# A change to a kernel

A Trainium2 kernel in raw Bass. Each change is traced through the code before it is run; then its result is given, and at the end why.

## The inputs

From the reference program:

~~~python
kernel_name = 'mk_perceiver_d1_seqx_r2_cd80c0'
~~~

The reference program's inputs, by name, type and shape:

~~~text
x: float32 [2, 128, 1024]
ctx_1024: float32 [2, 2048, 512]
mask_BxS2_bf1: bool [2, 2048]
L0_xattn_Wq: float32 [1024, 2048]
L0_xattn_Wk: float32 [512, 1024]
L0_xattn_Wv: float32 [512, 1024]
L0_xattn_Wo: float32 [2048, 1024]
L0_attn_mask: int32 [2, 1, 1024]
L0_attn_in_proj_w: float32 [8512, 1024]
L0_attn_conv_w: float32 [4352, 1, 4]
L0_attn_conv_b: float32 [4352]
L0_attn_A_log: float32 [64]
L0_attn_dt_bias: float32 [64]
L0_attn_D: float32 [64]
L0_attn_norm_w: float32 [4096]
L0_attn_out_proj_w: float32 [1024, 4096]
L0_ffn_gate_w: float32 [16, 1024]
L0_ffn_w1: float32 [16, 1408, 1024]
L0_ffn_w2: float32 [16, 1024, 704]
L0_ffn_shared_w1: float32 [2816, 1024]
L0_ffn_shared_w2: float32 [1024, 1408]
~~~

## The kernel

This version passes the check below. Parts that the changes do not touch are left out, as marked.

~~~python
from contextlib import ExitStack
import concourse.bass as bass
from concourse import mybir
ALU = mybir.AluOpType
ACT = mybir.ActivationFunctionType
AX = mybir.AxisListType
F32 = mybir.dt.float32
F32R = mybir.dt.float32r
U8 = mybir.dt.uint8
P = 128
BATCH, SEQ, DM = 2, 128, 1024
KD = DM // P
TOK = BATCH * SEQ
# ... lines 14 to 20 left out
INTER, NST, SSM_H, HP = 4096, 128, 64, 64
XB = INTER // P
# ... lines 23 to 30 left out
HALF = 512
class Chain:
    def __init__(self, eng, sem, base=0):
        self.eng, self.sem, self.base, self.n = eng, sem, base, 0
    def link(self, ins):
        self.n += 1
        ins.then_inc(self.sem, 1)
        self.eng.wait_ge(self.sem, self.base + self.n)
# ... lines 39 to 47 left out
        mm = pe.matmul(out, sl, mh, start=False, stop=last and i == n - 1)
# ... lines 49 to 53 left out
def layernorm_block(nc, sems, round_, t, quads, load_x=None):
    x_in, chain, var_ready, std_ready, xn_ready, turned, hi_written, lo_written = sems
    two, four = 2 * round_, 4 * round_
    with nc.Block() as block:
# ... lines 58 to 63 left out
        def _(dve):
            c = Chain(dve, chain, 5 * round_)
            if load_x is not None:
                dve.wait_ge(x_in, 16 * BATCH)
            c.link(dve.memset(t.eps[:, :], EPS))
            for b in range(BATCH):
                for h in range(2):
                    ins = dve.bn_stats(t.stats[:, b, h, :], t.x_res[:, b, h * HALF:(h + 1) * HALF])
                c.link(ins)
                dve.bn_aggr(t.meanvar[:, b, :], t.stats[:, b, :, :]).then_inc(var_ready, 1)
            for b in range(BATCH):
                dve.wait_ge(std_ready, two + b + 1)
                c.link(dve.reciprocal(t.rstd[:, b:b + 1], t.std[:, b:b + 1]))
                rows, to = (by_quad(t.x_res[:, b, :]), blocks_by_quad(t.xn[:, b, :])) if quads else (t.x_res[:, b, :], t.xn[:, b, :])
                dve.tensor_scalar(to, rows, t.meanvar[:, b, 0:1],
                                  t.rstd[:, b:b + 1], ALU.subtract, ALU.mult).then_inc(xn_ready, 1)
            for b in range(BATCH):
                for g in range(2):
# ... lines 82 to 84 left out
                    at = (slice(None), slice(4 * g, 4 * g + 4), slice(b * SEQ, (b + 1) * SEQ))
# ... lines 86 to 88 left out
        def _(act):
# ... lines 90 to 93 left out
            for b in range(BATCH):
                for g in range(2):
# ... lines 96 to 98 left out
                    act.activation(t.xn_hi[:, 4 * g:4 * g + 4, b * SEQ:(b + 1) * SEQ], bank,
                                   ACT.Copy).then_inc(hi_written, 1)
        @block.tensor
        def _(pe):
            for b in range(BATCH):
                pe.wait_ge(xn_ready, two + b + 1)
                for g in range(2):
                    for k in range(4):
                        at = (4 * g + k) * P
                        mm = pe.transpose(t.bank[2 * b + g][:, k * P:(k + 1) * P],
                                          t.xn[:, b, at:at + P], t.ident[:, :])
                    mm.then_inc(turned, 1)
def attention_block(nc, sem, ctx_in, mask, Wq, Wk, Wv, Wo, t, a):
# ... lines 112 to 127 left out
    chain, max_done, rinv_done = sem("att_chain"), sem("max_done"), sem("rinv_done")
    S = [t.bank[3], t.bank[4]]
    J = [t.bank[5], t.bank[6]]
    PTB = [S[0], S[1], J[1]]
    R = t.bank[7]
# ... lines 133 to 136 left out
    with nc.Block() as block:
        @block.sync
        def _(sp):
            def load_kv(n, g):
                sp.wait_ge(kv_lo, n + 1)
                for i, w in enumerate((Wk, Wv)):
                    src = w.rearrange("(k p) n -> p k n", p=P)[:, :, bass.ds(g * HD, HD)]
                    sp.dma_start(a.kv_nat[:, i, :, :], src).then_inc(kv_loaded, 16)
            def load_wq(n, g, first=False):
# ... lines 146 to 148 left out
                src = Wq.rearrange("(k p) n -> p k n", p=P)[:, :, bass.ds(g * 2 * HD, 2 * HD)]
                sp.dma_start(a.w_nat[:, :].rearrange("p (k n) -> p k n", k=KD), src).then_inc(wq_loaded, 16)
            def load_wo(n, g, last=False):
# ... lines 152 to 155 left out
                src = Wo.rearrange("(m p) n -> p m n", p=P)[:, bass.ds(g * 2, 2), :]
# ... lines 157 to 205 left out
        def _(act):
# ... lines 207 to 248 left out
            def weigh_steps(n, last=False):
# ... lines 250 to 253 left out
                act.activation(a.rb[:, :], R[:, 0:2 * SEQ], ACT.Copy).then_inc(rb_read, 1)
# ... lines 255 to 289 left out
        def _(dve):
            c = Chain(dve, chain)
# ... lines 292 to 308 left out
            def scores(n):
                for j in range(2):
                    for ch in range(CH):
# ... lines 312 to 315 left out
                        dve.tensor_tensor_reduce(out=a.p[:, j, at], in0=S[u % 2][:, :], in1=a.mask_bias[:, at],
                                                 scale=1.0, scalar=LOWEST, op0=ALU.add, op1=ALU.max,
# ... lines 318 to 322 left out
                    dve.tensor_scalar(a.negmax[:, j:j + 1], a.rowmax[:, j:j + 1], -SCALE, None,
                                      ALU.mult).then_inc(negmax_ready, 1)
            def inverse_sum(n, b):
# ... lines 326 to 328 left out
                dve.tensor_scalar(a.rinv[:, :], a.rinv[:, :], a.any_valid[:, b:b + 1], None,
                                  ALU.mult).then_inc(rinv_done, 1)
                dve.wait_ge(rinv_done, 2 * n + 2)
                for j in range(2):
                    dve.tensor_scalar(a.diag[:, j * SEQ:(j + 1) * SEQ], t.ident[:, :], a.rinv[:, j:j + 1],
                                      None, ALU.mult).then_inc(diag_ready, 1)
            def pv_steps(n):
# ... lines 336 to 341 left out
                dve.tensor_tensor(a.ot[:, :], PVB[:, 0:2 * SEQ], a.rb[:, :], ALU.mult).then_inc(ot_ready, 1)
# ... lines 343 to 345 left out
            for b in range(BATCH):
# ... lines 347 to 350 left out
                c.link(dve.tensor_reduce(a.any_valid[:, b:b + 1], a.mask_bias[:, :], AX.X, ALU.max))
                c.link(dve.tensor_scalar(a.mask_bias[:, :], a.mask_bias[:, :], 1.0, -MASKED,
                                         ALU.subtract, ALU.mult))
# ... lines 354 to 374 left out
                for h in range(2):
                    at = slice(h * HALF, (h + 1) * HALF)
                    dve.tensor_tensor(t.x_res[:, b, at], t.bank[h][:, :], t.x_res[:, b, at],
                                      ALU.add).then_inc(out_read, 1)
        @block.tensor
        def _(pe):
# ... lines 381 to 391 left out
            def project_q(n, b):
                pe.wait_ge(wq_lo, n + 2)
                pe.wait_ge(k_lo, CH * n + 4)
                at = slice(b * SEQ, (b + 1) * SEQ)
                for j in range(2):
                    ws = [slice(k * 2 * HD + j * HD, k * 2 * HD + (j + 1) * HD) for k in range(KD)]
                    mm = split3(pe, J[0][:, j * SEQ:(j + 1) * SEQ],
# ... lines 399 to 401 left out
            def project_v(n, first=False, out_before_last_turn=None):
# ... lines 403 to 411 left out
                def turn(c):
# ... lines 413 to 417 left out
                    for r in range(4):
                        mm = pe.transpose(R[:, r * P:(r + 1) * P], a.v_stage[:, c % 2, r * P:(r + 1) * P],
                                          t.ident[:, :])
# ... lines 421 to 428 left out
            def scores(n):
                pe.wait_ge(k_lo, CH * n + CH)
                pe.wait_ge(q_lo, n + 1)
                for j in range(2):
                    for c in range(CH):
# ... lines 434 to 438 left out
                        qs, at = slice(j * SEQ, (j + 1) * SEQ), slice(c * HALF, (c + 1) * HALF)
# ... lines 440 to 442 left out
            def broadcast_inverse(n):
                pe.wait_ge(diag_ready, 2 * n + 2)
                pe.wait_ge(vt_lo, CH * n + CH)
                pe.matmul(R[:, 0:2 * SEQ], t.ones[:, :], a.diag[:, :], start=True, stop=True).then_inc(rb_filled, 1)
            def weigh_values(n):
                def turn(r):
                    if r >= 3:
                        pe.wait_ge(pt_lo, GR * n + r - 1)
                    for q in range(2):
                        for j in range(2):
                            s = (2 * r + q) * P
                            mm = pe.transpose(PTB[r % 3][:, (2 * q + j) * P:(2 * q + j + 1) * P],
                                              a.p[:, j, s:s + P], t.ident[:, :])
                    mm.then_inc(pt_filled, 1)
                def weigh(r):
                    pe.wait_ge(pt_lo, GR * n + r + 2)
                    pairs = [((a.v_hi[:, 2 * r + q, :], a.v_lo[:, 2 * r + q, :]),
                              (a.pt_hi[:, r % 3, q * 2 * SEQ:(q + 1) * 2 * SEQ],
                               a.pt_lo[:, r % 3, q * 2 * SEQ:(q + 1) * 2 * SEQ])) for q in range(2)]
                    return split3(pe, PVB[:, 0:2 * SEQ], pairs, r == 0, r == GR - 1)
# ... lines 463 to 472 left out
            def project_out(n, last):
                pe.wait_ge(wo_lo, n + 3)
                pe.wait_ge(ot_lo, n + 1)
                for j in range(2):
                    at = slice(j * SEQ, (j + 1) * SEQ)
# ... lines 478 to 486 left out
            for b in range(BATCH):
# ... lines 488 to 492 left out
                for i in range(SB):
# ... lines 494 to 501 left out
                    for c in range(KC):
                        mm = pe.transpose(t.bank[2 + i % 4][:, c * P:(c + 1) * P], half[:, c * P:(c + 1) * P],
                                          t.ident[:, :])
# ... lines 505 to 523 left out
def accumulate(pe, t, f, hi, lo, s, last):
    for b in range(BATCH):
        rows = slice(b * SEQ, (b + 1) * SEQ)
        for h in range(2):
            at = slice(h * HALF, (h + 1) * HALF)
            mm = split3(pe, t.bank[2 * b + h][:, :],
                        [((hi[:, rows], lo[:, rows]), (f.w_hi[:, s, 2, at], f.w_lo[:, s, 2, at]))], False, last)
# ... lines 531 to 534 left out
def mixer_head_block(nc, sem, in_proj, conv_w, conv_b, A_log, dt_bias, D, norm_w, t, m):
# ... lines 536 to 539 left out
    projected, copied, conved, tanhed, bc_ready = (sem(f"head_{x}") for x in ("proj", "copied", "conved", "tanhed", "bc"))
    g_filled, zdt_ready, exp_dt, w_ready, ln_dt, a_ready, padded, m_zeroed = (
        sem(f"head_{x}") for x in ("g", "zdt", "expdt", "w", "lndt", "a", "padded", "mzero"))
    chain, dtT_ready = sem("head_chain"), sem("head_dtT")
    BANKS = [0, 1, 2, 3, 4]
    with nc.Block() as block:
        @block.sync
        def _(sp):
# ... lines 548 to 551 left out
            sp.dma_start(m.convb[:, :], conv_b.rearrange("(i p) -> p i", p=P), allow_slow_non_contiguous=True).then_inc(consts, 16)
            sp.dma_start(m.normw[:, :], norm_w.rearrange("(i p) -> p i", p=P), allow_slow_non_contiguous=True).then_inc(consts, 16)
            for j in range(2):
                src = bc(D.rearrange("(a i two) -> a two i", a=1, two=2)[:, j, :], 0, HP)
                sp.dma_start(m.dcol[j * HP:(j + 1) * HP, :], src, allow_slow_non_contiguous=True).then_inc(consts, 16)
# ... lines 557 to 559 left out
        def _(pool):
            pool.memset(m.xpad[:, :, :], 0.0).then_inc(padded, 1)
            pool.memset(m.xdt[:, :, :, :], 0.0).then_inc(m_zeroed, 1)
            pool.memset(m.sumsq[:, :], 0.0).then_inc(m_zeroed, 1)
            pool.wait_ge(m_zeroed, 2)
        @block.scalar
        def _(act):
            for w, n in enumerate((P, P, SSM_H)):
                act.wait_ge(tiles[w], 16)
                act.activation(blocks_by_quad(nat[0:n, w, :]), by_quad(m.head_rows[0:n, w, :]), ACT.Copy).then_inc(arranged, 1)
            for q in range(5):
                act.wait_ge(turned, q + 1)
                w, half = q // 2, q % 2
                act.activation(wh[:, 0, w, half * HALF:(half + 1) * HALF], t.bank[q][:, :],
                               ACT.Copy).then_inc(hi_w, 1)
            act.wait_ge(padded, 1)
            for n in range(2):
                act.wait_ge(projected, n + 1)
                if n:
                    act.wait_ge(conved, 1)
                act.activation(m.xpad[:, :, 3:3 + SEQ], t.bank[5 + n][:, 0:TOK].rearrange("p (b s) -> p b s", b=BATCH),
                               ACT.Copy).then_inc(copied, 1)
                act.wait_ge(conved, n + 1)
                if n:
                    act.wait_ge(bc_ready, 1)
                act.activation(m.th[:, :], m.z[:, :], ACT.Tanh, scale=0.5).then_inc(tanhed, 1)
            act.wait_ge(zdt_ready, 1)
            act.activation(m.e_dt[:, :, :], m.nabs[:, :, :], ACT.Exp).then_inc(exp_dt, 1)
            act.activation(m.ea[:, :], m.alog[:, :], ACT.Exp).then_inc(exp_dt, 1)
            act.wait_ge(w_ready, 1)
            act.activation(m.ln_dt[:, :, :], m.w_dt[:, :, :], ACT.Ln).then_inc(ln_dt, 1)
            act.wait_ge(a_ready, 1)
            act.activation(m.a_hi[:, :, :], m.a[:, :, :], ACT.Copy).then_inc(ln_dt, 1)
        @block.vector
        def _(dve):
            c = Chain(dve, chain)
            for q in range(5):
                dve.wait_ge(hi_w, q + 1)
                w, half = q // 2, q % 2
                at = (slice(None), 0, w, slice(half * HALF, (half + 1) * HALF))
                dve.tensor_tensor(wl[at], t.bank[q][:, :], wh[at].bitcast(F32), ALU.subtract).then_inc(lo_w, 1)
            dve.wait_ge(projected, 3)
            dve.tensor_copy(m.dtT[:, :], t.bank[7][0:SSM_H, 0:TOK]).then_inc(dtT_ready, 1)
            dve.wait_ge(consts, 16 * 7)
            for n in range(2):
# ... lines 605 to 611 stand in the diff
            dve.wait_ge(projected, 4)
            c.link(dve.tensor_tensor(m.zdt[:, :, :], t.bank[1][:, 0:2 * SSM_H].rearrange("p (b h) -> p b h", b=BATCH),
                                     bc(m.dtb[:, :].rearrange("p (a h) -> p a h", a=1), 1, BATCH), ALU.add))
            dve.scalar_tensor_tensor(m.nabs[:, :, :], m.zdt[:, :, :], -1.0, m.zdt[:, :, :], ALU.mult, ALU.min).then_inc(zdt_ready, 1)
            dve.wait_ge(exp_dt, 1)
            dve.tensor_scalar(m.w_dt[:, :, :], m.e_dt[:, :, :], 1.0, None, ALU.add).then_inc(w_ready, 1)
            dve.wait_ge(w_ready, 1)
            c.link(dve.tensor_scalar(m.d_dt[:, :, :], m.w_dt[:, :, :], 1.0, None, ALU.subtract))
            c.link(dve.tensor_scalar(m.is0[:, :, :], m.d_dt[:, :, :], 0.0, None, ALU.is_equal))
            c.link(dve.tensor_tensor(m.d_dt[:, :, :], m.d_dt[:, :, :], m.is0[:, :, :], ALU.add))
            c.link(dve.reciprocal(m.d_dt[:, :, :], m.d_dt[:, :, :]))
            c.link(dve.tensor_tensor(m.d_dt[:, :, :], m.d_dt[:, :, :], m.e_dt[:, :, :], ALU.mult))
            c.link(dve.tensor_tensor(m.is0[:, :, :], m.is0[:, :, :], m.e_dt[:, :, :], ALU.mult))
            dve.wait_ge(ln_dt, 1)
            c.link(dve.tensor_tensor(m.d_dt[:, :, :], m.d_dt[:, :, :], m.ln_dt[:, :, :], ALU.mult))
            c.link(dve.tensor_tensor(m.d_dt[:, :, :], m.d_dt[:, :, :], m.is0[:, :, :], ALU.add))
            c.link(dve.scalar_tensor_tensor(m.zdt[:, :, :], m.zdt[:, :, :], 0.0, m.d_dt[:, :, :], ALU.max, ALU.add))
            dve.tensor_scalar(m.dth[:, :, :], m.zdt[:, :, :], 0.5, None, ALU.mult)
            dve.wait_ge(exp_dt, 2)
            dve.scalar_tensor_tensor(m.a[:, :, :], m.zdt[:, :, :], -1.0,
                                     bc(m.ea[:, :].rearrange("p (a h) -> p a h", a=1), 1, BATCH),
                                     ALU.mult, ALU.mult).then_inc(a_ready, 1)
            dve.wait_ge(ln_dt, 2)
            dve.tensor_tensor(m.a_lo[:, :, :], m.a[:, :, :], m.a_hi[:, :, :].bitcast(F32), ALU.subtract)
            dve.tensor_scalar(m.dcol[:, :], m.dcol[:, :], 0.5, None, ALU.mult)
            c.link(dve.tensor_scalar(m.normw[:, :], m.normw[:, :], 0.5, None, ALU.mult))
            dve.wait_ge(g_filled, 1)
            c.link(dve.scalar_tensor_tensor(m.gm[:, :, :], t.bank[0][:, 0:TOK].rearrange("p (b s) -> p b s", b=BATCH),
                                            0.25, bc(t.tri[:, :].rearrange("p (a l) -> p a l", a=1), 1, BATCH),
                                            ALU.mult, ALU.mult))
        @block.tensor
        def _(pe):
            for w in range(3):
                n = SSM_H if w == 2 else P
                pe.wait_ge(arranged, w + 1)
                for half in range(1 if w == 2 else 2):
                    blocks = KD if w == 2 else 4
                    for r in range(blocks):
                        k = 4 * half + r
                        mm = pe.transpose(t.bank[2 * w + half][:, r * n:(r + 1) * n],
                                          nat[0:n, w, k * P:(k + 1) * P], t.ident[0:n, 0:n])
                    mm.then_inc(turned, 1)
            for w in range(2):
                pe.wait_ge(lo_w, 2 * w + 2)
                ks = [slice(k * P, (k + 1) * P) for k in range(KD)]
                split3(pe, t.bank[5 + w][:, 0:TOK], [((wh[:, 0, w, ks[k]], wl[:, 0, w, ks[k]]),
                                                       (t.xn_hi[:, k, :], t.xn_lo[:, k, :])) for k in range(KD)],
                       True, True).then_inc(projected, 1)
            pe.wait_ge(lo_w, 5)
            hs = [slice(k * SSM_H, (k + 1) * SSM_H) for k in range(KD)]
            split3(pe, t.bank[7][0:SSM_H, 0:TOK],
                   [((wh[:, 0, 2, hs[k]], wl[:, 0, 2, hs[k]]), (t.xn_hi[:, k, :], t.xn_lo[:, k, :]))
                    for k in range(KD)], True, True).then_inc(projected, 1)
            pe.wait_ge(dtT_ready, 1)
            for b in range(BATCH):
                mm = pe.transpose(t.bank[1][:, b * SSM_H:(b + 1) * SSM_H], m.dtT[:, b * SEQ:(b + 1) * SEQ],
                                  t.ident[0:SSM_H, 0:SSM_H])
            mm.then_inc(projected, 1)
            pe.wait_ge(bc_ready, 2)
            for b in range(BATCH):
# ... lines 672 to 688 stand in the diff
    cols_loaded = [sem(f"mix_cols{s}") for s in range(2)]
    turned, hi_rows, lo_x, lo_gate = (sem("mix_" + x) for x in ("turned", "hi", "lox", "logate"))
    cols_turned, hi_cols, lo_cols = (sem("mix_" + x) for x in ("colsturned", "hicols", "locols"))
    x_filled, x_copied, conved, tanh_x, xs_ready = (sem("mix_" + x) for x in ("x", "xcopied", "conved", "tanhx", "xs"))
    xt_filled, xdt_ready, atri_ready, s_filled, exp_done, m_ready = (
        sem("mix_" + x) for x in ("xt", "xdt", "atri", "s", "exp", "m"))
    gate_filled, tanh_g, y_filled, y_ready, ynw_ready, sq_done = (
        sem("mix_" + x) for x in ("gate", "tanhg", "y", "yready", "ynw", "sq"))
    yn_hi, yn_lo, mixed, sum_filled, var_ready, std_ready, rstd_ready = (
        sem("mix_" + x) for x in ("ynhi", "ynlo", "mixed", "sum", "var", "std", "rstd"))
    dchain, pchain = sem("mix_dchain"), sem("mix_pchain")
    STEPS = XB
    W = 2
    CREDIT = 4
    with nc.Block() as block:
        @block.sync
        def _(sp):
            def load_rows(i, w, s):
                for a in range(4):
                    src = in_proj[bass.ds(i * P + (0 if w else INTER), P), a * 2 * P:(a + 1) * 2 * P]
                    sp.dma_start(m.nat[a * Q:(a + 1) * Q, s, w, :].rearrange("p (b h) -> p b h", b=4),
                                 src.rearrange("(b o) h -> o b h", o=Q)).then_inc(rows_loaded[w][s], 16)
            def load_cols(i, s):
                src = out_proj.rearrange("(h p) i -> p h i", p=P)[:, :, bass.ds(i * P, P)]
                sp.dma_start(m.nat_c[:, s, :].rearrange("p (h i) -> p h i", h=KD), src).then_inc(cols_loaded[s], 16)
            def step(i, u):
                sp.wait_ge(turned, 2 * i + 7)
                load_rows(i + 2, 1, u)
                load_cols(i, u)
                load_rows(i + 3, 0, 1 - u)
            load_rows(0, 0, 0)
            load_rows(0, 1, 0)
            load_rows(1, 0, 1)
            load_rows(1, 1, 1)
            sp.wait_ge(turned, CREDIT + 1)
            load_rows(2, 0, 0)
            with sp.Fori(0, STEPS // W - 2) as r:
                for u in range(W):
                    step(r * W + u, u)
            step(STEPS - 4, 0)
            for i in range(STEPS - 3, STEPS):
                sp.wait_ge(turned, min(2 * i + 7, 2 * STEPS + CREDIT))
# ... lines 731 to 734 left out
        def _(pool):
            def scan_weights(i):
                tri = bc(bc(t.tri[:, :].rearrange("p (x y l) -> p x y l", x=1, y=1), 1, BATCH), 2, 2)
                for dst, src in ((m.atri_hi, m.a_hi[:, :, :].bitcast(F32)), (m.atri_lo, m.a_lo[:, :, :])):
                    col = bc(src[:, :, bass.ds(i * 2, 2)].rearrange("p b (j l) -> p b j l", l=1), 3, SEQ)
                    ins = pool.tensor_tensor(dst[:, :].rearrange("p (b j l) -> p b j l", b=BATCH, j=2), tri, col, ALU.mult)
                ins.then_inc(atri_ready, 1)
# ... lines 742 to 745 left out
            def step(i, u, last=False):
# ... lines 747 to 749 left out
                pool.tensor_tensor(m.mt[:, :].rearrange("p (b j l) -> p b j l", b=BATCH, j=2), ev, gm,
                                   ALU.mult).then_inc(m_ready, 1)
# ... lines 752 to 755 left out
                c = Chain(pool, pchain, 2 * i)
                c.link(pool.tensor_tensor(m.yg[:, :], m.y[:, :], m.sg[:, :], ALU.mult))
                c.link(pool.tensor_tensor(m.yg[:, :], m.yg[:, :], m.yg[:, :], ALU.mult))
                pool.tensor_tensor(m.sumsq[:, :], m.sumsq[:, :], m.yg[:, :], ALU.add).then_inc(sq_done, 1)
# ... lines 760 to 769 left out
        def _(act):
# ... lines 771 to 776 left out
            def copy_x(i):
                act.wait_ge(x_filled, i + 1)
                act.wait_ge(conved, i + 1)
                act.activation(m.xpad[:, :, 3:3 + SEQ], XBK[:, 0:TOK].rearrange("p (b s) -> p b s", b=BATCH),
                               ACT.Copy).then_inc(x_copied, 1)
            def tanh_of_x(i):
                act.wait_ge(conved, i + 2)
                act.activation(m.th[:, :], m.z[:, :], ACT.Tanh, scale=0.5).then_inc(tanh_x, 1)
            def step(i, u, last=False, rows=True):
                act.wait_ge(s_filled, i + 1)
                act.activation(m.e[:, :], SBK[:, :], ACT.Exp).then_inc(exp_done, 1)
                act.wait_ge(gate_filled, i + 1)
                act.activation(m.thg[:, :], GBK[:, 0:TOK], ACT.Tanh, scale=0.5).then_inc(tanh_g, 1)
                if not last:
                    hi(i + 1, 1, 1 - u)
                hi_half_cols(i, u, 0)
                if rows:
                    hi(i + 2, 0, u)
                if not last:
                    copy_x(i + 1)
                hi_half_cols(i, u, 1)
                if not last:
                    tanh_of_x(i + 1)
                act.wait_ge(ynw_ready, i + 1)
                act.activation(m.yn_hi[:, u, :], m.ynw[:, :], ACT.Copy).then_inc(yn_hi, 1)
            hi(0, 0, 0)
            hi(0, 1, 0)
            copy_x(0)
            hi(1, 0, 1)
            tanh_of_x(0)
            with act.Fori(0, STEPS // W - 1) as r:
                for u in range(W):
                    step(r * W + u, u)
            step(STEPS - 2, 0, rows=False)
            step(STEPS - 1, 1, last=True, rows=False)
            act.wait_ge(var_ready, 1)
            act.activation(m.std[:, :], m.var[:, :], ACT.Sqrt, bias=t.eps[:, 0:1]).then_inc(std_ready, 1)
        @block.vector
        def _(dve):
            def turn_rows(i, w, s, landed):
                dve.wait_ge(lo_gate if w else lo_x, i + 1)
                dve.wait_ge(rows_loaded[w][s], landed)
                dve.transpose(m.wt[:, w, :].rearrange("p (k b o) -> p b k o", k=KD, b=4),
                              m.nat[:, s, w, :].rearrange("p (b k h) -> p b k h", b=4, k=KD)).then_inc(turned, 1)
            def split_x_rows(i, s):
                dve.wait_ge(hi_rows, 2 * i + 1)
                dve.tensor_tensor(m.w_lo[:, s, 0, :], m.wt[:, 0, :], m.w_hi[:, s, 0, :].bitcast(F32),
                                  ALU.subtract).then_inc(lo_x, 1)
            def split_half_cols(i, s, half):
# ... lines 826 to 838 stand in the diff
                for j in range(2):
                    at = slice(j * HP, (j + 1) * HP)
                    ins = dve.tensor_tensor(
                        m.xdt[:, :, j, at],
                        YBK[:, 0:TOK].rearrange("p (b c) -> p b c", b=BATCH)[:, :, at],
# ... lines 844 to 850 stand in the diff
                dve.wait_ge(tanh_g, i + 1)
                dve.wait_ge(sq_done, i + 1)
                dve.scalar_tensor_tensor(m.sg[:, :], m.thg[:, :], 1.0, GBK[:, 0:TOK], ALU.add, ALU.mult)
                split_half_cols(i, u, 0)
# ... lines 855 to 871 stand in the diff
            dve.sem_inc(conved, 1)
            turn_rows(0, 0, 0, 64)
# ... lines 874 to 881 stand in the diff
            step(STEPS // W - 1, 0, rows=False)
            step(STEPS // W - 1, 1, last=True, rows=False)
            dve.wait_ge(sum_filled, 1)
            dve.tensor_scalar(m.var[:, :], XBK[:, 0:BATCH], 0.25 / INTER, None, ALU.mult).then_inc(var_ready, 1)
            dve.wait_ge(std_ready, 1)
            dve.reciprocal(m.rstd[:, :], m.std[:, :]).then_inc(rstd_ready, 1)
            dve.wait_ge(rstd_ready, 1)
            dve.wait_ge(mixed, 1)
            for b in range(BATCH):
                for h in range(2):
                    at = slice(h * HALF, (h + 1) * HALF)
                    dve.scalar_tensor_tensor(t.x_res[:, b, at], t.bank[2 * b + h][:, :], m.rstd[:, b:b + 1],
                                             t.x_res[:, b, at], ALU.mult, ALU.add)
        @block.tensor
        def _(pe):
            def project_x(i, s):
                pe.wait_ge(lo_x, i + 2)
                project(pe, t, m, XBK[:, 0:TOK], 0, s).then_inc(x_filled, 1)
            def turn_half_cols(i, u, half):
                pe.wait_ge(lo_cols, 2 * i + (half + 2))
                for r in range(4):
                    mm = pe.transpose(SBK[:, r * P:(r + 1) * P],
                                      m.nat_c[:, u, (4 * half + r) * P:(4 * half + r + 1) * P], t.ident[:, :])
                mm.then_inc(cols_turned, 1)
            def sum_products(i, s, last=False):
                pe.wait_ge(lo_cols, 2 * i + 4)
                pe.wait_ge(yn_lo, i + 1)
                mm = accumulate(pe, t, m, m.yn_hi[:, s, :], m.yn_lo[:, s, :], s, last)
                if last:
                    mm.then_inc(mixed, 1)
            def step(r, u, first=False, last=False):
# ... lines 913 to 919 stand in the diff
                pe.matmul(SBK[:, :], t.after[:, :], m.atri_hi[:, :], start=True, stop=False)
                pe.matmul(SBK[:, :], t.after[:, :], m.atri_lo[:, :], start=False, stop=True).then_inc(s_filled, 1)
                pe.wait_ge(lo_gate, i + 2)
                project(pe, t, m, GBK[:, 0:TOK], 1, u).then_inc(gate_filled, 1)
                pe.wait_ge(cols_loaded[u], 16 * r + 16)
                pe.wait_ge(exp_done, i + 1)
                turn_half_cols(i, u, 0)
                if not last:
                    project_x(i + 1, 1 - u)
                turn_half_cols(i, u, 1)
                pe.wait_ge(xdt_ready, i + 1)
                pe.wait_ge(m_ready, i + 1)
                for b in range(BATCH):
                    for j in range(2):
                        at = (2 * b + j) * SEQ
                        mm = pe.matmul(YBK[:, b * SEQ:(b + 1) * SEQ], m.xdt[:, b, j, :], m.mt[:, at:at + SEQ],
                                       start=j == 0, stop=j == 1)
                mm.then_inc(y_filled, 1)
                if not first:
                    sum_products(i - 1, 1 - u)
            pe.sem_inc(cols_turned, CREDIT)
            zero_sums(pe, t)
            project_x(0, 0)
            step(0, 0, first=True)
            step(0, 1)
            with pe.Fori(1, STEPS // W - 1) as r:
                for u in range(W):
                    step(r, u)
            step(STEPS // W - 1, 0)
            step(STEPS // W - 1, 1, last=True)
            sum_products(STEPS - 1, 1, last=True)
            pe.wait_ge(sq_done, STEPS + 1)
            for b in range(BATCH):
                mm = pe.matmul(XBK[:, b:b + 1], m.sumsq[:, b * SEQ:(b + 1) * SEQ], t.ones[:, 0:1],
                               start=True, stop=True)
            mm.then_inc(sum_filled, 1)
def router_block(nc, sem, gate_w, t, r):
    loaded, turned, gw_hi, gw_lo = (sem("rt_" + x) for x in ("loaded", "turned", "hi", "lo"))
    logits_filled, max_ready, exp_done, comb_ready, comb_turned, combT_ready, spread, spread_read = (
        sem("rt_" + x) for x in ("logits", "max", "exp", "comb", "cturned", "cT", "spread", "sread"))
    logitT_ready = sem("rt_logitT")
    sel_steps, ltri_ready, chain = sem("rt_sel"), sem("rt_ltri"), sem("rt_chain")
    TILES = PAIRS
    with nc.Block() as block:
# ... lines 964 to 968 left out
        def _(pool):
# ... lines 970 to 973 left out
            pool.affine_select(out=r.ltri[:, :, :], in_=r.ltri[:, :, :], compare_op=ALU.is_gt, fill=0.0, base=0,
                               pattern=[[1, EXPERTS], [-1, EXPERTS]], channel_multiplier=0).then_inc(ltri_ready, 1)
            for half in range(2):
                view = r.sel[:, :, half * HP:(half + 1) * HP]
                pool.affine_select(out=view, in_=view, compare_op=ALU.not_equal, fill=1.0, base=-half,
# ... lines 979 to 994 left out
        def _(dve):
            c = Chain(dve, chain)
# ... lines 997 to 1002 left out
            c.link(dve.tensor_copy(r.logit[:, :, :], t.bank[2][:, 0:BATCH * EXPERTS].rearrange("p (b e) -> p b e", b=BATCH)))
            c.link(dve.tensor_reduce(r.negmax[:, :], r.logit[:, :, :], AX.X, ALU.max))
            dve.tensor_scalar(r.negmax[:, :], r.negmax[:, :], -1.0, None, ALU.mult).then_inc(max_ready, 1)
            dve.wait_ge(exp_done, 2)
            c.link(dve.reciprocal(r.psum[:, :], r.psum[:, :]))
            dve.wait_ge(ltri_ready, 1)
            for b in range(BATCH):
                c.link(dve.tensor_scalar(r.prob[:, b, :], r.prob[:, b, :], r.psum[:, b:b + 1], None, ALU.mult))
                pj = bc(r.prob[:, b, :].rearrange("p (a j) -> p a j", a=1), 1, EXPERTS)
                pe_ = bc(r.prob[:, b, :].rearrange("p (e a) -> p e a", a=1), 2, EXPERTS)
                c.link(dve.tensor_tensor(r.eq[:, :, :], pj, pe_, ALU.is_equal))
                c.link(dve.tensor_tensor(r.eq[:, :, :], r.eq[:, :, :], r.ltri[:, :, :], ALU.mult))
                c.link(dve.tensor_tensor(r.gt[:, :, :], pj, pe_, ALU.is_gt))
                c.link(dve.tensor_tensor(r.gt[:, :, :], r.gt[:, :, :], r.eq[:, :, :], ALU.add))
                c.link(dve.tensor_reduce(r.rank[:, :], r.gt[:, :, :], AX.X, ALU.add))
                dve.scalar_tensor_tensor(r.weight[:, b, :], r.rank[:, :], TOPK - 0.5, r.prob[:, b, :], ALU.is_lt,
                                         ALU.mult).then_inc(comb_ready, 1)
        @block.tensor
        def _(pe):
            pe.wait_ge(loaded, 64)
            for k in range(KD):
                mm = pe.transpose(t.bank[0][:, k * EXPERTS:(k + 1) * EXPERTS], r.gw[:, k * P:(k + 1) * P],
                                  t.ident[0:EXPERTS, 0:EXPERTS])
# ... lines 1026 to 1036 left out
            for b in range(BATCH):
                mm = pe.transpose(t.bank[2][:, b * EXPERTS:(b + 1) * EXPERTS], r.logitT[:, b * SEQ:(b + 1) * SEQ],
                                  t.ident[0:EXPERTS, 0:EXPERTS])
            mm.then_inc(logits_filled, 1)
            for b in range(BATCH):
                pe.wait_ge(comb_ready, b + 1)
                mm = pe.transpose(t.bank[7][0:EXPERTS, b * SEQ:(b + 1) * SEQ], r.weight[:, b, :], t.ident[:, :])
# ... lines 1044 to 1053 left out
def ffn_block(nc, sem, w1, w2, sw1, sw2, out, t, f, comb):
# ... lines 1055 to 1070 left out
    with nc.Block() as block:
        @block.sync
        def _(sp):
# ... lines 1074 to 1081 left out
            def rows_of(q, j):
                def src(a):
                    return w1.rearrange("e (s o) h -> o (e s) h", s=4)[
                        j * Q:(j + 1) * Q, bass.ds(q * 8, 8), a * 2 * P:(a + 1) * 2 * P]
                return src
            def cols_of(q):
                def src(a, col, n):
                    at = a % 2 * QW + col
                    return w2.rearrange("e (b p) i -> p e b i", p=Q)[
                        :, bass.ds(q * 2 + a // 2, 1), :, at:at + n].rearrange("p e b i -> p (e b) i")
# ... lines 1092 to 1096 left out
            def shared_cols(a, col, n):
                return sw2.rearrange("(b p) i -> p b i", p=Q)[:, :, a * QW + col:a * QW + col + n]
            def pair(q, rows, cols, next_cols):
                for j in range(JB):
                    load_rows(q * JB + j, j, rows(j))
# ... lines 1102 to 1117 left out
        def _(pool):
# ... lines 1119 to 1122 left out
            def pair(q, last=False):
                pool.tensor_copy(f.cw[:, :], comb[:, bass.ds(q, 1), :].rearrange("p a s -> p (a s)")).then_inc(cw_ready, 1)
                pool.wait_ge(cw_ready, q + 1)
                for j in range(JB):
# ... lines 1127 to 1129 left out
                    pool.tensor_tensor(f.sgc[:, :], f.sg[:, :], f.cw[:, :], ALU.mult).then_inc(sgc_ready, 1)
# ... lines 1131 to 1169 left out
        def _(dve):
            def turn_rows(q, j, w, shared=False):
# ... lines 1172 to 1178 left out
                for e in range(2):
                    at = 4 * w + 2 * e if shared else 4 * e + 2 * w
                    ins = dve.transpose(
                        f.wt[:, w, :].rearrange("p (k b o) -> p b k o", k=KD, b=4)[:, 2 * e:2 * e + 2],
                        f.nat[:, slot(j), at:at + 2, :].rearrange("p c (k h) -> p c k h", k=KD))
                ins.then_inc(turned, 1)
# ... lines 1185 to 1194 left out
            def pair(q, last=False, before_last=False):
                for j in range(JB):
# ... lines 1197 to 1202 left out
                    dve.tensor_tensor(f.a[:, :], UBK[:, 0:TOK], f.sgc[:, :], ALU.mult).then_inc(act_ready, 1)
# ... lines 1204 to 1226 left out
            for b in range(BATCH):
                for h in range(2):
                    at = slice(h * HALF, (h + 1) * HALF)
                    dve.tensor_tensor(t.x_res[:, b, at], t.bank[2 * b + h][:, :], t.x_res[:, b, at],
                                      ALU.add).then_inc(y_ready, 1)
# ... lines 1232 to 1257 left out
def program(nc, x, ctx_1024, mask, Wq, Wk, Wv, Wo, in_proj_w, conv_w, conv_b, A_log, dt_bias, D, norm_w,
            out_proj_w, gate_w, w1, w2, shared_w1, shared_w2, out):
    with ExitStack() as whole:
# ... lines 1261 to 1263 left out
            def sb(name, shape, dt=F32):
                return stack.enter_context(nc.sbuf_tensor(prefix + name, shape, dt))
            return sb
        t = Tensors()
        sb = maker(whole, "t_")
# ... lines 1269 to 1271 left out
        t.ident = sb("ident", [P, P])
        t.ones = sb("ones", [P, P])
        t.tri = sb("tri", [P, P])
        t.after = sb("after", [P, P], F32R)
# ... lines 1276 to 1283 left out
        with nc.sbuf_tensor("after_f", [P, P], F32) as after_f, nc.Block() as block:
            @block.gpsimd
            def _(pool):
                pool.memset(t.ident[:, :], 0.0).then_inc(made, 1)
# ... lines 1288 to 1292 left out
                pool.affine_select(out=t.ident[:, :], in_=t.ident[:, :], compare_op=ALU.not_equal, fill=1.0, base=0,
                                   pattern=[[-1, P]], channel_multiplier=1)
                pool.affine_select(out=t.tri[:, :], in_=t.tri[:, :], compare_op=ALU.is_ge, fill=0.0, base=0,
                                   pattern=[[1, P]], channel_multiplier=-1)
                pool.affine_select(out=after_f[:, :], in_=after_f[:, :], compare_op=ALU.is_gt, fill=0.0, base=0,
# ... lines 1298 to 1300 left out
        def layernorm(**kw):
            with ExitStack() as stack:
                t.xn = stack.enter_context(nc.sbuf_tensor(f"ln{len(normed)}_xn", [P, BATCH, DM], F32))
# ... lines 1304 to 1306 left out
        ln_sems = [sem("ln_" + x) for x in ("x_in", "chain", "var", "std", "xn", "turned", "hi", "lo")]
        layernorm(load_x=x)
        with ExitStack() as stack:
# ... lines 1310 to 1318 left out
            a.q_hi = sb("q_hi", [P, 2 * SEQ], F32R)
            a.q_lo = sb("q_lo", [P, 2 * SEQ], F32R)
# ... lines 1321 to 1332 left out
            a.mark = sb("mark", [P, 8])
            a.chunkmax = sb("chunkmax", [P, 8])
            a.rowmax = sb("rowmax", [P, 2])
            a.negmax = sb("negmax", [P, 2])
            a.psum = sb("psum", [P, 2])
            a.rinv = sb("rinv", [P, 2])
            a.diag = sb("diag", [P, 2 * SEQ])
            a.rb = sb("rb", [P, 2 * SEQ])
            a.ot = sb("ot", [P, 2 * SEQ])
            a.ot_hi = sb("ot_hi", [P, 2 * SEQ], F32R)
            a.ot_lo = sb("ot_lo", [P, 2 * SEQ], F32R)
            attention_block(nc, sem, ctx_1024, mask, Wq, Wk, Wv, Wo, t, a)
        layernorm()
        with ExitStack() as stack:
            m = Tensors()
            sb = maker(stack, "m_")
            m.head_rows = sb("head_rows", [P, 3, DM])
            m.head_nat = sb("head_nat", [P, 3, DM])
            m.nat = sb("nat", [P, 2, 2, DM])
            m.nat_c = sb("nat_c", [P, 2, DM])
            m.wt = sb("wt", [P, 2, DM])
            m.w_hi = sb("w_hi", [P, 2, 3, DM], F32R)
            m.w_lo = sb("w_lo", [P, 2, 3, DM], F32R)
            m.convw = sb("convw", [P, XB + 2, 4])
            m.convb = sb("convb", [P, XB + 2])
            m.normw = sb("normw", [P, XB])
            m.dcol = sb("dcol", [P, XB])
            m.dtb = sb("dtb", [P, SSM_H])
            m.alog = sb("alog", [P, SSM_H])
            m.ea = sb("ea", [P, SSM_H])
            m.zdt = sb("zdt", [P, BATCH, SSM_H])
            m.nabs = sb("nabs", [P, BATCH, SSM_H])
            m.e_dt = sb("e_dt", [P, BATCH, SSM_H])
            m.w_dt = sb("w_dt", [P, BATCH, SSM_H])
            m.ln_dt = sb("ln_dt", [P, BATCH, SSM_H])
            m.d_dt = sb("d_dt", [P, BATCH, SSM_H])
            m.is0 = sb("is0", [P, BATCH, SSM_H])
            m.dth = sb("dth", [P, BATCH, SSM_H])
            m.a = sb("a", [P, BATCH, SSM_H])
            m.a_lo = sb("a_lo", [P, BATCH, SSM_H])
            m.a_hi = sb("a_hi", [P, BATCH, SSM_H], F32R)
# ... lines 1374 to 1380 stand in the diff
            m.ynw = sb("ynw", [P, TOK])
            m.yg = sb("yg", [P, TOK])
            m.sumsq = sb("sumsq", [P, TOK])
            m.dtT = sb("dtT", [SSM_H, TOK])
            m.bc = sb("bc", [P, 2, TOK])
            m.gm = sb("gm", [P, BATCH, SEQ])
            m.xdt = sb("xdt", [P, BATCH, 2, P])
            m.atri_hi = sb("atri_hi", [P, HALF], F32R)
            m.atri_lo = sb("atri_lo", [P, HALF], F32R)
            m.e = sb("e", [P, HALF])
            m.mt = sb("mt", [P, HALF])
            m.yn_hi = sb("yn_hi", [P, 2, TOK], F32R)
            m.yn_lo = sb("yn_lo", [P, 2, TOK], F32R)
            m.var = sb("var", [P, BATCH])
            m.std = sb("std", [P, BATCH])
            m.rstd = sb("rstd", [P, BATCH])
            mixer_head_block(nc, sem, in_proj_w, conv_w, conv_b, A_log, dt_bias, D, norm_w, t, m)
            mixer_block(nc, sem, in_proj_w, out_proj_w, t, m)
        layernorm()
        with ExitStack() as stack:
            comb = stack.enter_context(nc.sbuf_tensor("comb", [P, PAIRS + 1, TOK], F32))
            with ExitStack() as inner:
                r = Tensors()
                r.comb = comb
                sb = maker(inner, "r_")
                r.gw = sb("gw", [EXPERTS, DM])
                r.gw_hi = sb("gw_hi", [P, KD * EXPERTS], F32R)
                r.gw_lo = sb("gw_lo", [P, KD * EXPERTS], F32R)
                r.logit = sb("logit", [P, BATCH, EXPERTS])
                r.prob = sb("prob", [P, BATCH, EXPERTS])
                r.weight = sb("weight", [P, BATCH, EXPERTS])
                r.negmax = sb("negmax", [P, BATCH])
                r.psum = sb("psum", [P, BATCH])
                r.ltri = sb("ltri", [P, EXPERTS, EXPERTS])
                r.eq = sb("eq", [P, EXPERTS, EXPERTS])
                r.gt = sb("gt", [P, EXPERTS, EXPERTS])
                r.logitT = sb("logitT", [EXPERTS, TOK])
                r.rank = sb("rank", [P, EXPERTS])
                r.sel = sb("sel", [EXPERTS, PAIRS, P])
                r.combT = sb("combT", [EXPERTS, TOK])
                router_block(nc, sem, gate_w, t, r)
            f = Tensors()
# ... lines 1423 to 1439 left out
def kernel(**inputs):
# ... lines 1441 to 1451 left out
    args.append(nc.dram_tensor("out", (BATCH, SEQ, DM), F32, kind="ExternalOutput").ap())
# ... lines 1453 to 1455 left out
~~~

## The check

Each version is built for the chip and then run in the instruction-level simulator with its race detector on. The run must end, and the outputs must be finite and agree with the reference within bounds. A version can fail by a data race, a semaphore race, a deadlock, NaN or inf, wrong values, a read of memory that it has not written, or a refusal by the build. The simulator fills memory that was never written with NaN and refuses most reads of bytes that still belong to an earlier tile.

## Change 1, to the kernel above

~~~diff
--- before.py
+++ after.py
@@ -605,7 +605,8 @@
                 dve.wait_ge(copied, n + 1)
                 if n:
                     dve.wait_ge(bc_ready, 1)
-                conv(dve, c, m, XB + n, conved)
+                conv(dve, chain, c.n, m, XB + n, conved)
+                c.n += CONV_LINKS
                 dve.wait_ge(tanhed, n + 1)
                 dve.scalar_tensor_tensor(m.bc[:, n, :], m.th[:, :], 1.0, m.z[:, :], ALU.add,
                                          ALU.mult).then_inc(bc_ready, 1)
@@ -672,17 +673,21 @@
                 at = slice(b * SEQ, (b + 1) * SEQ)
                 mm = pe.matmul(t.bank[0][:, at], m.bc[:, 0, at], m.bc[:, 1, at], start=True, stop=True)
             mm.then_inc(g_filled, 1)
-def conv(dve, c, m, i, done):
-    z = m.z[:, :].rearrange("p (b s) -> p b s", b=BATCH)
+CONV_LINKS = 3 * BATCH
+def conv(dve, chain, base, m, i, done):
     def col(k):
         return m.convw[:, bass.ds(i, 1), k:k + 1].rearrange("p a k -> p (a k)")
-    c.link(dve.tensor_scalar(z, m.xpad[:, :, 0:SEQ], col(0), m.convb[:, bass.ds(i, 1)], ALU.mult, ALU.add))
-    for k in range(1, 4):
-        ins = dve.scalar_tensor_tensor(z, m.xpad[:, :, k:k + SEQ], col(k), z, ALU.mult, ALU.add)
-        if k < 3:
-            c.link(ins)
-        else:
-            ins.then_inc(done, 1)
+    for k in range(4):
+        for b in range(BATCH):
+            z, x = m.z[:, b * SEQ:(b + 1) * SEQ], m.xpad[:, b, k:k + SEQ]
+            if k:
+                dve.wait_ge(chain, base + (BATCH * (k - 1) + b + 1))
+                ins = dve.scalar_tensor_tensor(z, x, col(k), z, ALU.mult, ALU.add)
+            else:
+                ins = dve.tensor_scalar(z, x, col(0), m.convb[:, bass.ds(i, 1)], ALU.mult, ALU.add)
+            if k < 3:
+                ins.then_inc(chain, 1)
+    ins.then_inc(done, 1)
 def mixer_block(nc, sem, in_proj, out_proj, t, m):
     SBK, YBK, XBK, GBK = t.bank[4], t.bank[5], t.bank[6], t.bank[7]
     rows_loaded = [[sem(f"mix_rows{w}_{s}") for s in range(2)] for w in range(2)]
@@ -826,13 +831,13 @@
                 at = (slice(None), s, 2, slice(half * HALF, (half + 1) * HALF))
                 dve.wait_ge(hi_cols, 2 * i + (half + 1))
                 dve.tensor_tensor(m.w_lo[at], SBK[:, :], m.w_hi[at].bitcast(F32), ALU.subtract).then_inc(lo_cols, 1)
-            def make_x(i):
+            def make_x(i, s):
                 dve.wait_ge(tanh_x, i + 1)
-                dve.scalar_tensor_tensor(m.xs[:, :], m.th[:, :], 1.0, m.z[:, :], ALU.add,
+                dve.scalar_tensor_tensor(m.xs[:, s, :], m.th[:, :], 1.0, m.z[:, :], ALU.add,
                                          ALU.mult).then_inc(xs_ready, 1)
             def convolve(i):
                 dve.wait_ge(x_copied, i + 1)
-                conv(dve, Chain(dve, dchain, 3 * i), m, i, conved)
+                conv(dve, dchain, CONV_LINKS * i, m, i, conved)
             def step(r, u, last=False, rows=True):
                 i = r * W + u
                 dve.wait_ge(xt_filled, i + 1)
@@ -844,7 +849,6 @@
                         bc(m.dth[:, :, bass.ds(i * 2 + j, 1)], 2, HP), ALU.mult)
                 ins.then_inc(xdt_ready, 1)
                 if not last:
-                    split_x_rows(i + 1, 1 - u)
                     turn_rows(i + 1, 1, 1 - u, 64 * r + 64 * (1 + u))
                 if rows:
                     turn_rows(i + 2, 0, u, 64 * r + 128)
@@ -855,17 +859,19 @@
                 if not last:
                     convolve(i + 1)
                 dve.wait_ge(y_filled, i + 1)
-                dve.scalar_tensor_tensor(m.y[:, :], m.xs[:, :], m.dcol[:, bass.ds(i, 1)], YBK[:, 0:TOK], ALU.mult,
+                dve.scalar_tensor_tensor(m.y[:, :], m.xs[:, u, :], m.dcol[:, bass.ds(i, 1)], YBK[:, 0:TOK], ALU.mult,
                                          ALU.add).then_inc(y_ready, 1)
+                if not last:
+                    make_x(i + 1, 1 - u)
+                split_half_cols(i, u, 1)
                 dve.wait_ge(y_ready, i + 1)
                 dve.scalar_tensor_tensor(m.ynw[:, :], m.y[:, :], m.normw[:, bass.ds(i, 1)], m.sg[:, :], ALU.mult,
                                          ALU.mult).then_inc(ynw_ready, 1)
-                if not last:
-                    make_x(i + 1)
+                if rows:
+                    split_x_rows(i + 2, u)
                 dve.wait_ge(yn_hi, i + 1)
                 dve.tensor_tensor(m.yn_lo[:, u, :], m.ynw[:, :], m.yn_hi[:, u, :].bitcast(F32),
                                   ALU.subtract).then_inc(yn_lo, 1)
-                split_half_cols(i, u, 1)
             dve.sem_inc(turned, CREDIT)
             dve.sem_inc(lo_x, 1)
             dve.sem_inc(lo_cols, 2)
@@ -874,8 +880,9 @@
             turn_rows(0, 1, 0, 64)
             split_x_rows(0, 0)
             turn_rows(1, 0, 1, 64)
+            split_x_rows(1, 1)
             convolve(0)
-            make_x(0)
+            make_x(0, 0)
             with dve.Fori(0, STEPS // W - 1) as r:
                 for u in range(W):
                     step(r, u)
@@ -913,7 +920,7 @@
                 i = r * W + u
                 pe.wait_ge(xs_ready, i + 1)
                 for b in range(BATCH):
-                    mm = pe.transpose(YBK[:, b * P:(b + 1) * P], m.xs[:, b * SEQ:(b + 1) * SEQ], t.ident[:, :])
+                    mm = pe.transpose(YBK[:, b * P:(b + 1) * P], m.xs[:, u, b * SEQ:(b + 1) * SEQ], t.ident[:, :])
                 mm.then_inc(xt_filled, 1)
                 pe.wait_ge(atri_ready, i + 1)
                 pe.wait_ge(lo_cols, 2 * i + 2)
@@ -1374,7 +1381,7 @@
             m.xpad = sb("xpad", [P, BATCH, SEQ + 3])
             m.z = sb("z", [P, TOK])
             m.th = sb("th", [P, TOK])
-            m.xs = sb("xs", [P, TOK])
+            m.xs = sb("xs", [P, 2, TOK])
             m.thg = sb("thg", [P, TOK])
             m.sg = sb("sg", [P, TOK])
             m.y = sb("y", [P, TOK])
~~~

### Trace

1. The diff, hunk by hunk.
 - Head block: `conv` now takes `chain, c.n`, and `c.n += CONV_LINKS` follows.
 - `conv`: four operations over both batches become eight over one batch each, on `m.z`, `m.xpad` and the chain semaphore.
 - `make_x(i, s)` writes `m.xs[:, s, :]`; `convolve` uses base `CONV_LINKS * i` on `dchain`.
 - `step`: `split_x_rows(i + 1, 1 - u)` leaves the start, and `split_x_rows(i + 2, u)` appears near the end (`lo_x`, `m.w_lo`, `m.wt`).
 - `step` tail: `make_x(i + 1, 1 - u)` and `split_half_cols(i, u, 1)` move ahead of the `ynw` operation.
 - Prologue: `split_x_rows(1, 1)` is added, and `make_x(0, 0)` replaces `make_x(0)`.
 - PE transposes read `m.xs[:, u, ...]`; `m.xs` becomes `[P, 2, TOK]`.

2. Do the chain counts in `conv` match? With base B, k=0 raises the semaphore to B+1 (b=0) and B+2 (b=1). k=1 waits for B+1 and B+2 and raises to B+3 and B+4. k=2 waits for B+3, B+4 and raises to B+5, B+6. k=3 waits for B+5, B+6 and raises nothing on the chain. That is six increments, which equals `CONV_LINKS = 3 * BATCH`. Each wait names exactly the previous operation on the same half of `z`, so every same-engine read after write has its semaphore.

3. Can B+1 be met by the wrong increment? Both increments come from VectorE, which the Trainium skill's TensorE page calls strict FIFO; here the b=0 operation finishes ahead of b=1. The final `ins.then_inc(done, 1)` sits on k=3, b=1, after the unsignalled k=3, b=0. The bn_stats pair in `layernorm_block` signals the same way, and the FIFO order covers the earlier half.

4. Head bookkeeping: n=0 uses base 0 and ends at 6, n=1 uses base 6 and ends at 12, and `c.n` is 12. The next `c.link` raises to 13 and waits for 13. The n=1 overwrite of `z` follows `bc_ready` ≥ 1. In the mixer, `convolve(0)` takes 1..6, `convolve(15)` starts at 90, and `convolve(31)` starts at 186 and ends at 192. No other printed user of `dchain` exists. These agree.

5. Operands: `m.xpad[:, b, k:k + SEQ]` is [128, 128] fp32 with k+128 ≤ 131, inside the padded row. `z` is [128, 128] and the scalars are [P, 1]. All are in SBUF and legal for VectorE.

6. Is `lo_x` starved by the moved split? It begins with one credit. Prologue splits 0 and 1 bring it to 3. `turn_rows(1, 0, ...)` needs 2, and split 0 has already run. In step i, `turn_rows(i + 2, 0, ...)` needs i+3. At i=0 that is 3, present. Step 0 then does split 2, giving 4, and step 1 needs 4. At i=29 the need is 32, and splits 0..30 give 32. Step 29 then does split 31 for a total of 33. PE `project_x(31)` in step 30 needs 33. Steps 30 and 31 have `rows=False` and do no split. The total is 32 splits, unchanged.

7. Does the prologue deadlock? `split_x_rows(1, 1)` waits for `hi_rows` ≥ 3, the third ACT `hi`. ACT runs `copy_x(0)` before it, needing `x_filled` 1 and `conved` 1. `conved` has its credit. PE `project_x(0)` needs `lo_x` ≥ 2, met by split 0, which is issued earlier. `turn_rows(1, 0, ...)` is also issued before the split. ACT can therefore reach `hi(1, 0, 1)` without `convolve(0)`.

8. Does a middle step deadlock, for example i=10? Split 12 waits for `hi_rows` ≥ 25. ACT step 10 gives 24 from `hi(11, 1, ...)` and 25 from `hi(12, 0, ...)`, before its `ynw_ready` wait. The needed turn was issued at the step start. `make_x(11, ...)` waits for `tanh_x` ≥ 12; ACT issues it after `hi_half_cols(10, u, 1)`. PE `turn_half_cols(10, u, 1)` needs `lo_cols` ≥ 23, supplied by half 0 before `convolve(11)`. The moved `split_half_cols(10, u, 1)` waits for `hi_cols` ≥ 22, which ACT also gives before waiting for `ynw_ready`. No cycle appears in the printed lines; the bodies of `hi` and `hi_half_cols` are left out.

9. Do the splits overwrite live weights? Split i+2 writes `w_lo` slot u, type 0, last read by PE `project_x(i, u)` in step i-1. VectorE has waited for `y_filled` ≥ i+1 by then, and TensorE matmuls complete in order. It reads `wt[:, 0, :]`, which only `turn_rows(i + 3, 0, ...)` overwrites in the next step. The `w_hi` source was produced by the `hi` it waits for. ACT's earlier overwrite of `w_hi` slot u follows `x_filled` ≥ i+1 in its own `copy_x(i)`, and the turn's `lo_x` ≥ i+3 covers the old split.

10. Can `make_x` ahead of the `y_ready` wait expose YBK? PE step i+1 waits for `xs_ready` ≥ i+2, then overwrites YBK. The `y` operation reads YBK and precedes `make_x` on VectorE, so completion of `make_x` implies the read is over. `m.xs` slots: `make_x(i + 1, 1 - u)` replaces data last used in step i-1 by the `y` operation on this queue and by PE transposes, confirmed through `xt_filled`. PE step i+1 reads slot 1-u, the slot just written; step 0 reads slot 0 from `make_x(0, 0)`.

11. PE may now run ahead of `ynw`. SBK for i+1 needs `lo_cols` ≥ 2i+4, which comes after the half-1 split has read the bank. GBK for i+1 follows `xs_ready`, after `sg` has read it. ACT cannot write `thg` for i+1 until `ynw_ready` ≥ i+1. `ynw` reads `y` after `y_ready`, and `sg` precedes `y`. `sum_products(i)` still needs `yn_lo` ≥ i+1. `z` is rewritten only after `make_x` has read it, and `th` only after `conved` of the next convolution. Each of these closes on a printed wait.

12. Space: `m.xs` grows 1 KiB per partition. The printed mixer tensors come to about 140 KiB, and the printed shared matrices add little, so growth is small against roughly 208 KiB usable.

13. Forecast: no fault found. The riskiest new access is the PE overwrite of YBK after an earlier `xs_ready`; `pe.wait_ge(xs_ready, i + 1)` together with VectorE's in-order completion closes it. The remaining risk lies in the omitted `hi` and Pool waits.

Verdict before the run: it passes the check (chance of passing: 90 in 100).

### Result

The version passed the check.

## Why change 1 passed

A near version failed with a data race:

~~~text
RaceCondition: Single-core race (core 0)
WRITE(m_xs) without proper synchronization with prior op READ(m_xs) which is DVE instruction #959, but this WRITE is only synchronized with DVE instructions through #958.
Prior Instruction I-3765 : DVE TensorScalarPtr out=[dt.float32@m_y_set:[[256, 128], [1, 256]]] in=[dt.float32@m_xs_set:[[256, 128], [1, 256]], dt.float32@m_dcol_set:R[DVE_tmp_3768][[32, 128], [1, 1]], dt.float32@bank5_set:[[512, 128], [1, 256]]] op0=AluOpType.mult reverse0=False op1=AluOpType.add reverse1=False apply_transpose=False is_tensor_scalar_addr=False is_scalar_tensor_tensor=True is_tensor_tensor_scan=False negate_second_output=False  update:S[mix_yready]++1
[cut]
~~~

From that version to this one:

~~~diff
--- before.py
+++ after.py
@@ -832,7 +832,7 @@
                 dve.wait_ge(hi_cols, 2 * i + (half + 1))
                 dve.tensor_tensor(m.w_lo[at], SBK[:, :], m.w_hi[at].bitcast(F32), ALU.subtract).then_inc(lo_cols, 1)
-            def make_x(i):
+            def make_x(i, s):
                 dve.wait_ge(tanh_x, i + 1)
-                dve.scalar_tensor_tensor(m.xs[:, :], m.th[:, :], 1.0, m.z[:, :], ALU.add,
+                dve.scalar_tensor_tensor(m.xs[:, s, :], m.th[:, :], 1.0, m.z[:, :], ALU.add,
                                          ALU.mult).then_inc(xs_ready, 1)
             def convolve(i):
@@ -860,8 +860,8 @@
                     convolve(i + 1)
                 dve.wait_ge(y_filled, i + 1)
-                dve.scalar_tensor_tensor(m.y[:, :], m.xs[:, :], m.dcol[:, bass.ds(i, 1)], YBK[:, 0:TOK], ALU.mult,
+                dve.scalar_tensor_tensor(m.y[:, :], m.xs[:, u, :], m.dcol[:, bass.ds(i, 1)], YBK[:, 0:TOK], ALU.mult,
                                          ALU.add).then_inc(y_ready, 1)
                 if not last:
-                    make_x(i + 1)
+                    make_x(i + 1, 1 - u)
                 split_half_cols(i, u, 1)
                 dve.wait_ge(y_ready, i + 1)
@@ -883,5 +883,5 @@
             split_x_rows(1, 1)
             convolve(0)
-            make_x(0)
+            make_x(0, 0)
             with dve.Fori(0, STEPS // W - 1) as r:
                 for u in range(W):
@@ -921,5 +921,5 @@
                 pe.wait_ge(xs_ready, i + 1)
                 for b in range(BATCH):
-                    mm = pe.transpose(YBK[:, b * P:(b + 1) * P], m.xs[:, b * SEQ:(b + 1) * SEQ], t.ident[:, :])
+                    mm = pe.transpose(YBK[:, b * P:(b + 1) * P], m.xs[:, u, b * SEQ:(b + 1) * SEQ], t.ident[:, :])
                 mm.then_inc(xt_filled, 1)
                 pe.wait_ge(atri_ready, i + 1)
@@ -1382,5 +1382,5 @@
             m.z = sb("z", [P, TOK])
             m.th = sb("th", [P, TOK])
-            m.xs = sb("xs", [P, TOK])
+            m.xs = sb("xs", [P, 2, TOK])
             m.thg = sb("thg", [P, TOK])
             m.sg = sb("sg", [P, TOK])
~~~

The easiest place to break was the move of `make_x` ahead of `dve.wait_ge(y_ready, i + 1)`. In step i the `y` operation reads `m.xs`, and `make_x` for i+1 follows with no wait on that read's completion. `dve.wait_ge(tanh_x, i + 1)` inside it, called with i+1, is met by ACT work that does not depend on `y`.

With one buffer, that is the near version's fault. Its message names the DVE read in the `y` operation (out `m_y`, in `m_xs`, update `mix_yready`) as #959, while the write to `m_xs` is synchronized only through #958. The writer is likely `make_x(i + 1)`; the cut message does not print it.

Here `y` reads `m.xs[:, u, :]` and `make_x(i + 1, 1 - u)` writes the other slot. That slot was last read by `y` in step i-1, whose `dve.wait_ge(y_ready, i + 1)` has the value i there and has passed. PE's earlier transposes of it are covered by `dve.wait_ge(xt_filled, i + 1)`. In the kernel before the change, `make_x(i + 1)` stood after the `y_ready` wait, which protected the single buffer.

The deciding rule comes from the message: queue order alone does not order a DVE write after a prior DVE read. The VectorE page measures only same-engine read after write.

On a chip. No chip run of this version is shown, and a pass in the simulator leaves that open.

The trace in hindsight. Step 10 decided it: it saw that slot 1-u was last used in step i-1. Its closure for the DVE reader is only "on this queue", and it never names the previous step's `y_ready` wait, which is what orders that read. Step 13 ranked the YBK overwrite as riskiest rather than this slot. Recounted: six chain increments per `conv`, `dchain` ending at 192, `lo_x` 32 before and 33 after the split in step 29, `hi_rows` 25 in step 10, printed mixer tensors about 140 KiB. Step 8 rested partly on the left-out bodies of `hi` and `hi_half_cols`, and step 13 leaves the omitted Pool waits open; the pass settles both doubts for the simulator.

To carry over. When a VectorE write is moved ahead of a semaphore wait, check whether that wait ordered an earlier VectorE read of the same buffer; if a second slot replaces it, name the wait that covers that slot's last reader.
